# A change to a kernel

A Trainium2 kernel in raw Bass. Each change is traced through the code before it is run; then its result is given, and at the end why.

## The inputs

From the reference program:

~~~python
kernel_name = 'mk_dlrm_tower_d1_rec_r8_6d1f04'
~~~

The reference program's inputs, by name, type and shape:

~~~text
r_dense_features: float32 [2048, 128]
ids: int32 [2048, 26]
tbl_0: float32 [1250, 128]
tbl_1: float32 [125000, 128]
tbl_2: float32 [1000, 128]
tbl_3: float32 [1250, 128]
tbl_4: float32 [12500, 128]
tbl_5: float32 [1000, 128]
tbl_6: float32 [1000, 128]
tbl_7: float32 [12500, 128]
tbl_8: float32 [12500, 128]
tbl_9: float32 [1250, 128]
tbl_10: float32 [1000, 128]
tbl_11: float32 [1250, 128]
tbl_12: float32 [12500, 128]
tbl_13: float32 [1000, 128]
tbl_14: float32 [1000, 128]
tbl_15: float32 [12500, 128]
tbl_16: float32 [1250, 128]
tbl_17: float32 [12500, 128]
tbl_18: float32 [1250, 128]
tbl_19: float32 [12500, 128]
tbl_20: float32 [1000, 128]
tbl_21: float32 [1250, 128]
tbl_22: float32 [1000, 128]
tbl_23: float32 [1000, 128]
tbl_24: float32 [1000, 128]
tbl_25: float32 [1250, 128]
W_top1: float32 [607, 512]
b_top1: float32 [512]
W_top2: float32 [512, 256]
b_top2: float32 [256]
W_top3: float32 [256, 1]
~~~

## The kernel

This version passes the check below.

~~~python
from contextlib import ExitStack
import concourse.bass as bass
from concourse import mybir
ALU = mybir.AluOpType
ACT = mybir.ActivationFunctionType
F32 = mybir.dt.float32
BF16 = mybir.dt.bfloat16
F32R = mybir.dt.float32r
I32 = mybir.dt.int32
U32 = mybir.dt.uint32
P = 128
BATCH = 2048
DIM = 128
TABLES = 26
FEATS = TABLES + 1
FEATS_PAD = 32
LEFT = FEATS - 1
PAIRS = FEATS * (FEATS - 1) // 2
H1, H2 = 512, 256
TILES = BATCH // P
DUOS = TILES // 2
COLS = 2 * P
LANES = 4
QT = P // LANES
QD = 2 * QT
QB = 4
DOT_BANKS = QT // QB
PICK_SETS = [(5, 6), (13, 14), (23, 24)]
PICKED = [f for s in PICK_SETS for f in s]
SETS = len(PICK_SETS)
PICKS = len(PICKED)
PICK_ROWS = 1000
PICK_CHUNKS = 8
PICK_K = PICK_ROWS // PICK_CHUNKS
PARTS = 2
HIGH_BITS = -(1 << 12)
GATHERED = [f for f in range(TABLES) if f not in PICKED]
SLOTS = [0] + [f + 1 for f in GATHERED]
ROW_BUFS = 4
TB = 4
FEAT_BATCHES = -(-len(SLOTS) // TB)
TURN_BATCHES = -(-(LEFT // 2) // TB)
PCHUNKS = 3
PK = PAIRS // PCHUNKS
L1_STEP = TURN_BATCHES + PCHUNKS
L2_STEP = L1_STEP + H1 // P
L3_STEP = L2_STEP + H2 // P
TAIL_STEPS = L3_STEP + 1
PICK_PIECES = 4
BUILD_PIECES = 4
assert PK * PCHUNKS == PAIRS and PICK_K * PICK_CHUNKS == PICK_ROWS
assert FEAT_BATCHES % 2 == 0 and TAIL_STEPS % 2 == 0 and LEFT % 2 == 0
def runs(features):
    found = []
    for at, f in enumerate(features):
        if found and f == found[-1][1] + found[-1][2]:
            found[-1][2] += 1
        else:
            found.append([at, f, 1])
    return found
def pair_base(b):
    return b * (FEATS - 1) - b * (b - 1) // 2
def build(nc, dense, ids, tables, W1, b1, W2, b2, W3, out):
    with ExitStack() as ctx:
        def sb(name, shape, dt=F32):
            return ctx.enter_context(nc.sbuf_tensor(name, shape, dt))
        def ps(name, shape):
            return ctx.enter_context(nc.psum_tensor(name, shape, F32))
        def sem(name):
            return ctx.enter_context(nc.semaphore(name))
        idx = sb("idx", [P, ROW_BUFS, TABLES], I32)
        rows = sb("rows", [P, ROW_BUFS, len(SLOTS), DIM])
        feats = sb("feats", [P, 2, P, FEATS_PAD])
        dots = sb("dots", [P, LEFT, QD])
        pairs = sb("pairs", [QD, LANES, PAIRS])
        pairs_t = sb("pairs_t", [PK, PCHUNKS, COLS])
        dense_t = sb("dense_t", [P, 2, LANES, 2, QT])
        h1 = sb("h1", [P, H1 // P, COLS])
        h2 = sb("h2", [P, H2 // P, COLS])
        narrow = sb("narrow", [P, BATCH])
        y = narrow[FEATS_PAD:FEATS_PAD + 1, :]
        ids_t = narrow[0:2 * PICKS, 0:BATCH // 2].bitcast(BF16)
        spread = narrow[0:2 * PICKS, BATCH // 2:BATCH // 2 + PICKS * P // 2].bitcast(BF16).rearrange("k (t p) -> k t p", t=PICKS)
        ident = sb("ident", [P, P])
        w1_dense = sb("w1_dense", [P, H1])
        w1_dense2 = h1[:, 0:2, :].rearrange("p c s -> p (c s)")
        w1_pairs = sb("w1_pairs", [PK, PCHUNKS, H1])
        w2 = sb("w2", [P, H1 // P, H2])
        w3 = sb("w3", [P, H2 // P])
        bias1 = sb("bias1", [P, H1 // P])
        bias2 = sb("bias2", [P, H2 // P])
        parts = sb("parts", [PICK_K, PICKS, PARTS, PICK_CHUNKS, DIM], F32R)
        onehot = sb("onehot", [PICK_K, 2, PICK_CHUNKS, 2 * COLS], F32R)
        stage = [feats[0:PICK_K, 0, n * QT:(n + 1) * QT, :].rearrange("k (c s) f -> k c (s f)", c=PICK_CHUNKS) for n in range(2)]
        high = [feats[0:PICK_K, 1, n * QT:(n + 1) * QT, :].rearrange("k (c s) f -> k c (s f)", c=PICK_CHUNKS) for n in range(2)]
        spare = dots[:, :, :].rearrange("p b q -> p (b q)")
        ids_all = spare[:, 0:TILES * TABLES].bitcast(I32).rearrange("p (t f) -> p t f", t=TILES)
        spare = spare[:, TILES * TABLES:]
        ids_hl = spare[:, 0:TILES * 2 * PICKS].rearrange("p (t f) -> p t f", t=TILES)
        ids_hi = spare[:, TILES * 2 * PICKS:TILES * 3 * PICKS].bitcast(BF16)[:, 0:TILES * PICKS].rearrange("p (t f) -> p t f", t=TILES)
        row_int = sb("row_int", [P, PICK_CHUNKS], I32)
        row_of = sb("row_of", [P, PICK_CHUNKS])
        feat_ps = [ps(f"feat_ps{k}", [P, TB, P]) for k in range(2)]
        dot_ps = [ps(f"dot_ps{k}", [P, QB, P]) for k in range(2)]
        tail_ps = [ps(f"tail_ps{k}", [P, TB, P]) for k in range(2)]
        ids_ps = ps("ids_ps", [P, 2 * COLS])
        pick_ps = ps("pick_ps", [P, 2, COLS])
        idx_in = [sem(f"idx_in{i}") for i in range(ROW_BUFS)]
        dense_in = [sem(f"dense_in{i}") for i in range(ROW_BUFS)]
        rows_in = [sem(f"rows_in{i}") for i in range(ROW_BUFS)]
        sp_passed = sem("sp_passed")
        pool_passed = sem("pool_passed")
        pe_passed = sem("pe_passed")
        w1_in = sem("w1_in")
        w1p_in = sem("w1p_in")
        w2_in = sem("w2_in")
        small_in = sem("small_in")
        ids_in = sem("ids_in")
        table_in = [sem(f"table_in{k}") for k in range(2)]
        ident_zero = sem("ident_zero")
        ident_ready = sem("ident_ready")
        spread_zero = sem("spread_zero")
        spread_half = sem("spread_half")
        spread_ready = sem("spread_ready")
        row_int_ready = sem("row_int_ready")
        row_of_ready = sem("row_of_ready")
        feats_zero = sem("feats_zero")
        w1_summed = sem("w1_summed")
        ids_hi_ready = sem("ids_hi_ready")
        ids_hl_ready = sem("ids_hl_ready")
        ids_turned = sem("ids_turned")
        ids_t_ready = sem("ids_t_ready")
        high_ready = sem("high_ready")
        high_cut = sem("high_cut")
        low_cut = sem("low_cut")
        feat_done = sem("feat_done")
        dot_done = sem("dot_done")
        tail_done = sem("tail_done")
        spread_done = sem("spread_done")
        pick_done = sem("pick_done")
        feat_out = [sem("feat_out_dve"), sem("feat_out_act")]
        dot_out = sem("dot_out")
        tail_out = [sem("tail_out_act"), sem("tail_out_dve")]
        onehot_ready = sem("onehot_ready")
        pick_out = sem("pick_out")
        y_out = sem("y_out")
        y_v = y.rearrange("o (u i q j) -> o u j i q", u=DUOS, i=2, j=LANES)
        ids_v = ids.rearrange("(g i p) f -> p g i f", p=P, i=ROW_BUFS)
        dense_v = dense.rearrange("(g i p) d -> p g i d", p=P, i=ROW_BUFS)
        block = ctx.enter_context(nc.Block())
        @block.sync
        def _(sp):
            def load_tile(g, i):
                sp.dma_start(idx[:, i, :], ids_v[:, g, i, :] if isinstance(g, int) else
                             ids_v[:, bass.ds(g, 1), i, :].rearrange("p g f -> p (g f)")).then_inc(idx_in[i], 16)
                sp.dma_start(rows[:, i, 0, :], dense_v[:, g, i, :] if isinstance(g, int) else
                             dense_v[:, bass.ds(g, 1), i, :].rearrange("p g d -> p (g d)")).then_inc(dense_in[i], 16)
            def load_table(n):
                if n >= 2:
                    sp.wait_ge(low_cut, n - 1)
                sp.dma_start(stage[n % 2], tables[PICKED[n]].rearrange("(k c) d -> k c d", c=PICK_CHUNKS)
                             ).then_inc(table_in[n % 2], 16)
            load_tile(0, 0)
            sp.dma_start(ids_all, ids.rearrange("(t p) f -> p t f", p=P)).then_inc(ids_in, 16)
            load_table(0)
            load_table(1)
            for i in range(1, ROW_BUFS):
                load_tile(0, i)
            for n in range(2, PICKS):
                load_table(n)
            sp.dma_start(w1_pairs[:, :, :], W1[DIM:DIM + PAIRS, :].rearrange("(c k) n -> k c n", c=PCHUNKS)).then_inc(w1p_in, 16)
            sp.dma_start(w2[:, :, :], W2.rearrange("(c k) n -> k c n", k=P)).then_inc(w2_in, 16)
            with sp.Fori(1, TILES // ROW_BUFS) as g:
                for i in range(ROW_BUFS):
                    sp.wait_ge(feat_done, g * (ROW_BUFS * FEAT_BATCHES) + (i + 1 - ROW_BUFS) * FEAT_BATCHES)
                    sp.sem_inc(sp_passed, 1)
                    load_tile(g, i)
            sp.wait_ge(tail_out[1], DUOS * (TAIL_STEPS // 2) + 1)
            sp.dma_start(out.rearrange("(o s) one -> o (s one)", o=1), y).then_inc(y_out, 16)
            sp.wait_ge(y_out, 16)
        @block.gpsimd
        def _(pool):
            def gather_tile(i):
                for slot, f in enumerate(GATHERED):
                    pool.indirect_dma_start(
                        out=rows[:, i, 1 + slot, :], out_offset=None, in_=tables[f][:, :],
                        in_offset=bass.IndirectOffsetOnAxis(ap=idx[:, i, f:f + 1].bitcast(U32), axis=0),
                    ).then_inc(rows_in[i], 16)
            nc.gpsimd.memset(ident[:, :], 0.0).then_inc(ident_zero, 1)
            nc.gpsimd.memset(spread, 0.0).then_inc(spread_zero, 1)
            nc.gpsimd.iota(row_int[:, :], pattern=[[1, PICK_CHUNKS]], base=0, channel_multiplier=PICK_CHUNKS
                           ).then_inc(row_int_ready, 1)
            pool.wait_ge(ident_zero, 1)
            nc.gpsimd.affine_select(out=ident[:, :], in_=ident[:, :], compare_op=ALU.not_equal, fill=1.0,
                                    base=0, pattern=[[-1, P]], channel_multiplier=1).then_inc(ident_ready, 1)
            for part, before, after in ((0, spread_zero, spread_half), (1, spread_half, spread_ready)):
                pool.wait_ge(before, 1)
                nc.gpsimd.affine_select(out=spread, in_=spread, compare_op=ALU.not_equal, fill=1.0,
                                        base=-part * PICKS, pattern=[[-1, PICKS], [0, P]], channel_multiplier=1
                                        ).then_inc(after, 1)
            for i in range(ROW_BUFS):
                pool.wait_ge(idx_in[i], 16)
                gather_tile(i)
            with pool.Fori(1, TILES // ROW_BUFS) as g:
                for i in range(ROW_BUFS):
                    pool.wait_ge(idx_in[i], (g + 1) * 16)
                    pool.wait_ge(feat_done, g * (ROW_BUFS * FEAT_BATCHES) + (i + 1 - ROW_BUFS) * FEAT_BATCHES)
                    pool.sem_inc(pool_passed, 1)
                    gather_tile(i)
        @block.tensor
        def _(pe):
            def feat_batch(g, buf, b):
                if b == 0:
                    pe.wait_ge(dense_in[buf], (g + 1) * 16)
                    pe.wait_ge(rows_in[buf], (g + 1) * (16 * len(GATHERED)))
                n = buf * FEAT_BATCHES + b
                pe.wait_ge(feat_out[b % 2], g * (ROW_BUFS * FEAT_BATCHES // 2) + n // 2 + 1)
                for s in range(b * TB, min(b * TB + TB, len(SLOTS))):
                    mm = pe.transpose(feat_ps[b % 2][:, s % TB, :], rows[:, buf, s, :], ident[:, :])
                mm.then_inc(feat_done, 1)
            def dot_tile(g, duo, i, next_tile):
                buf = 2 * duo + i
                pe.wait_ge(feat_out[0], g * (ROW_BUFS * FEAT_BATCHES // 2) + (buf + 1) * (FEAT_BATCHES // 2) + 1)
                pe.wait_ge(feat_out[1], g * (ROW_BUFS * FEAT_BATCHES // 2) + (buf + 1) * (FEAT_BATCHES // 2) + 1)
                pe.wait_ge(pick_out, g * (2 * SETS) + (duo + 1) * SETS + 1)
                for k in range(DOT_BANKS):
                    pe.wait_ge(dot_out, g * (ROW_BUFS * DOT_BANKS) + buf * DOT_BANKS + k + 1)
                    for n in range(QB):
                        x = feats[:, i, (k * QB + n) * LANES:(k * QB + n + 1) * LANES, :]
                        mm = pe.matmul(dot_ps[k % 2][:, n, 0:LANES * LEFT], x.rearrange("d s f -> d (s f)"),
                                       x[:, :, 0:LEFT], start=True, stop=True)
                    mm.then_inc(dot_done, 1)
                    if next_tile and k < FEAT_BATCHES:
                        feat_batch(*next_tile, k)
            def spread_ids(u, before, k):
                pe.wait_ge(onehot_ready, before + k + 1)
                pe.sem_inc(pe_passed, 1)
                for t in range(2):
                    cols = slice(u * COLS, (u + 1) * COLS) if isinstance(u, int) else bass.ds(u * COLS, COLS)
                    mm = pe.matmul(ids_ps[:, t * COLS:(t + 1) * COLS], spread[:, 2 * k + t, :], ids_t[:, cols],
                                   start=True, stop=True)
                mm.then_inc(spread_done, 1)
            def pick(duo, before, k, pieces=range(PICK_PIECES)):
                for piece in pieces:
                    if piece == 0:
                        pe.wait_ge(onehot_ready, before + k + 2)
                        pe.wait_ge(pick_out, before + k + 1)
                    t, half = piece // 2, piece % 2
                    for c in range(half * PICK_CHUNKS // 2, (half + 1) * PICK_CHUNKS // 2):
                        for part in range(PARTS):
                            mm = pe.matmul(pick_ps[:, t, :], parts[:, 2 * k + t, part, c, :],
                                           onehot[:, (duo * SETS + k) % 2, c, t * COLS:(t + 1) * COLS],
                                           start=(c == 0 and part == 0), stop=(c == PICK_CHUNKS - 1 and part == PARTS - 1))
                    if piece == PICK_PIECES - 1:
                        mm.then_inc(pick_done, 1)
            def tail_free(g, duo, step):
                pe.wait_ge(tail_out[step % 2], g * TAIL_STEPS + duo * (TAIL_STEPS // 2) + step // 2 + 1)
            def tail_whole(g, duo, steps):
                pe.wait_ge(tail_out[0], g * TAIL_STEPS + duo * (TAIL_STEPS // 2) + (steps + 1) // 2 + 1)
                pe.wait_ge(tail_out[1], g * TAIL_STEPS + duo * (TAIL_STEPS // 2) + steps // 2 + 1)
            def turn(g, duo, m):
                if m == 0:
                    pe.wait_ge(dot_out, g * (ROW_BUFS * DOT_BANKS) + 2 * (duo + 1) * DOT_BANKS + 2)
                tail_free(g, duo, m)
                for h in range(m * TB, min(m * TB + TB, LEFT // 2)):
                    mm = pe.transpose(tail_ps[m % 2][:, h % TB, :], dots[:, 2 * h:2 * h + 2, :], ident[:, :])
                mm.then_inc(tail_done, 1)
            def turn_back(g, duo, c):
                if c == 0:
                    tail_whole(g, duo, TURN_BATCHES)
                m = TURN_BATCHES + c
                tail_free(g, duo, m)
                pe.sem_inc(pe_passed, 1)
                to = tail_ps[m % 2][0:PK, :, :].rearrange("p t s -> p (t s)")
                for j in range(LANES):
                    mm = pe.transpose(to[:, j * QD:(j + 1) * QD], pairs[:, j, c * PK:(c + 1) * PK], ident[0:QD, 0:QD])
                mm.then_inc(tail_done, 1)
            def layer1(g, duo):
                tail_whole(g, duo, L1_STEP)
                for n in range(H1 // P):
                    m = L1_STEP + n
                    tail_free(g, duo, m)
                    to, cols = tail_ps[m % 2][:, 0:2, :], slice(n * P, (n + 1) * P)
                    pe.matmul(to, w1_dense[:, cols], dense_t[:, duo, :, :, :].rearrange("d j i q -> d (j i q)"), start=True, stop=False)
                    for c in range(PCHUNKS):
                        mm = pe.matmul(to, w1_pairs[:, c, cols], pairs_t[:, c, :], start=False, stop=(c == PCHUNKS - 1))
                    mm.then_inc(tail_done, 1)
            def layer2(g, duo):
                tail_whole(g, duo, L2_STEP)
                for n in range(H2 // P):
                    m = L2_STEP + n
                    for c in range(H1 // P):
                        mm = pe.matmul(tail_ps[m % 2][:, 0:2, :], w2[:, c, n * P:(n + 1) * P], h1[:, c, :],
                                       start=(c == 0), stop=(c == H1 // P - 1))
                    mm.then_inc(tail_done, 1)
            def layer3(g, duo):
                tail_whole(g, duo, L3_STEP)
                for c in range(H2 // P):
                    mm = pe.matmul(tail_ps[L3_STEP % 2][0:1, 0:2, :], w3[:, c:c + 1], h2[:, c, :],
                                   start=(c == 0), stop=(c == H2 // P - 1))
                mm.then_inc(tail_done, 1)
            def step(g, duo, ahead):
                u, other, before = g * 2 + duo + 1, 1 - duo, g * (2 * SETS) + (duo + 1) * SETS
                def picks(k, *pieces):
                    if ahead:
                        pick(other, before, k, pieces)
                if ahead:
                    spread_ids(u, before, 0)
                dot_tile(g, duo, 0, (g, 2 * duo + 1))
                if ahead:
                    spread_ids(u, before, 1)
                dot_tile(g, duo, 1, (g + duo, 2 * other) if ahead else None)
                if ahead:
                    spread_ids(u, before, 2)
                picks(0, 0, 1)
                turn(g, duo, 0)
                turn(g, duo, 1)
                picks(0, 2)
                turn(g, duo, 2)
                turn(g, duo, 3)
                picks(0, 3)
                turn_back(g, duo, 0)
                turn_back(g, duo, 1)
                picks(1, 0)
                turn_back(g, duo, 2)
                picks(1, 1, 2)
                layer1(g, duo)
                picks(1, 3)
                layer2(g, duo)
                picks(2, 0, 1, 2, 3)
                layer3(g, duo)
            pe.sem_inc(pick_done, 2)
            pe.wait_ge(ident_ready, 1)
            pe.wait_ge(ids_hl_ready, 2)
            for m in range(TILES // TB):
                if m >= 2:
                    pe.wait_ge(ids_t_ready, m - 1)
                for t in range(TB):
                    mm = pe.transpose(tail_ps[m % 2][0:2 * PICKS, t, :], ids_hl[:, m * TB + t, :], ident[:, :])
                mm.then_inc(ids_turned, 1)
            pe.wait_ge(ids_t_ready, TILES // TB)
            pe.wait_ge(spread_ready, 1)
            spread_ids(0, 0, 0)
            for k in range(SETS):
                if k + 1 < SETS:
                    spread_ids(0, 0, k + 1)
                pe.wait_ge(high_cut, 2 * (k + 1))
                pe.wait_ge(low_cut, 2 * (k + 1))
                pick(0, 0, k)
            pe.wait_ge(feats_zero, 1)
            pe.wait_ge(w1_summed, 1)
            pe.wait_ge(w1p_in, 16)
            pe.wait_ge(w2_in, 16)
            pe.wait_ge(small_in, 48)
            for b in range(FEAT_BATCHES):
                feat_batch(0, 0, b)
            with pe.Fori(0, DUOS // 2 - 1) as g:
                step(g, 0, True)
                step(g, 1, True)
            step(DUOS // 2 - 1, 0, True)
            step(DUOS // 2 - 1, 1, False)
        def feat_views(i, b):
            features = SLOTS[b * TB:b * TB + TB]
            for at, f, n in runs(features):
                yield feats[:, i, :, f:f + n].rearrange("d s f -> d f s"), feat_ps[b % 2][:, at:at + n, :]
        def dot_views(i, k, j):
            at, low = i * QT + k * QB, FEATS_PAD * j
            return (dots[low:low + FEATS_PAD, :, at:at + QB],
                    dot_ps[k % 2][low:low + FEATS_PAD, :, j * LEFT:(j + 1) * LEFT].rearrange("a n b -> a b n"))
        def turn_views(m):
            for b in range(2 * m * TB, min(2 * m * TB + 2 * TB, LEFT)):
                low = QD * (b % 2)
                src = tail_ps[m % 2][low:low + QD, (b // 2) % TB, :].rearrange("p (j a) -> p j a", j=LANES)
                yield pairs[:, :, pair_base(b):pair_base(b) + LEFT - b], src[:, :, b + 1:FEATS]
        def turn_back_views(m):
            return pairs_t[:, m - TURN_BATCHES, :], tail_ps[m % 2][0:PK, 0:2, :].rearrange("p t s -> p (t s)")
        def layer_views(m):
            src = tail_ps[m % 2][:, 0:2, :].rearrange("p t s -> p (t s)")
            if m < L2_STEP:
                n = m - L1_STEP
                return h1[:, n, :], src, bias1[:, n:n + 1]
            n = m - L2_STEP
            return h2[:, n, :], src, bias2[:, n:n + 1]
        @block.vector
        def _(dve):
            def features(g, buf, b):
                dve.wait_ge(feat_done, g * (ROW_BUFS * FEAT_BATCHES) + buf * FEAT_BATCHES + b + 1)
                i = buf % 2
                if b == 0:
                    nc.vector.tensor_copy(dense_t[:, buf // 2, :, i, :], feat_ps[0][:, 0, :].rearrange("d (q j) -> d j q", j=LANES))
                for to, src in feat_views(i, b):
                    last = nc.vector.tensor_copy(to, src)
                last.then_inc(feat_out[0], 1)
            def build_onehot(duo, before, k, chunks=range(PICK_CHUNKS)):
                for c in chunks:
                    if c == 0:
                        dve.wait_ge(spread_done, before + k + 1)
                        dve.wait_ge(pick_done, before + k + 1)
                    last = nc.vector.tensor_scalar(onehot[:, (duo * SETS + k) % 2, c, :], ids_ps[0:PICK_K, :],
                                                   row_of[0:PICK_K, c:c + 1], None, ALU.is_equal)
                    if c == PICK_CHUNKS - 1:
                        last.then_inc(onehot_ready, 1)
            def tail(g, duo, m):
                dve.wait_ge(tail_done, g * (2 * TAIL_STEPS) + duo * TAIL_STEPS + m + 1)
                if m < TURN_BATCHES:
                    for to, src in turn_views(m):
                        last = nc.vector.tensor_copy(to, src)
                elif m < L1_STEP:
                    last = nc.vector.tensor_copy(*turn_back_views(m))
                elif m < L3_STEP:
                    to, src, bias = layer_views(m)
                    last = nc.vector.tensor_scalar(to, src, bias, 0.0, ALU.add, ALU.max)
                else:
                    u = g * 2 + duo
                    to = y_v[:, u, :, :, :] if isinstance(u, int) else \
                        y_v[:, bass.ds(u, 1), :, :, :].rearrange("o u j i q -> o (u j) i q")
                    src = tail_ps[m % 2][0:1, 0:2, :].rearrange("o t s -> o (t s)")
                    last = nc.vector.tensor_copy(to, src.rearrange("o (j i q) -> o j i q", j=LANES, i=2))
                last.then_inc(tail_out[1], 1)
            def step(g, duo, ahead):
                other, before = 1 - duo, g * (2 * SETS) + (duo + 1) * SETS
                for i, follows in ((0, (g, 2 * duo + 1)), (1, (g + duo, 2 * other) if ahead else None)):
                    for b in range(0, FEAT_BATCHES, 2):
                        if follows:
                            features(*follows, b)
                        if ahead:
                            build_onehot(other, before, i, range(b * PICK_CHUNKS // FEAT_BATCHES, (b + 2) * PICK_CHUNKS // FEAT_BATCHES))
                for m in range(1, TAIL_STEPS, 2):
                    tail(g, duo, m)
                    piece = (m - TURN_BATCHES + 1) // 2
                    if ahead and 0 <= piece < BUILD_PIECES:
                        build_onehot(other, before, 2, range(piece * PICK_CHUNKS // BUILD_PIECES, (piece + 1) * PICK_CHUNKS // BUILD_PIECES))
            for s in (feat_out[0], tail_out[1], onehot_ready):
                dve.sem_inc(s, 1)
            dve.wait_ge(row_int_ready, 1)
            nc.vector.tensor_copy(row_of[:, :], row_int[:, :]).then_inc(row_of_ready, 1)
            dve.wait_ge(ids_in, 16)
            for k, (f, _) in enumerate(PICK_SETS):
                last = nc.vector.tensor_copy(ids_hi[:, :, 2 * k:2 * k + 2], ids_all[:, :, f:f + 2])
            last.then_inc(ids_hi_ready, 1)
            dve.wait_ge(ids_hi_ready, 1)
            nc.vector.tensor_copy(ids_hl[:, :, 0:PICKS], ids_hi[:, :, :]).then_inc(ids_hl_ready, 1)
            for k, (f, _) in enumerate(PICK_SETS):
                last = nc.vector.tensor_tensor(ids_hl[:, :, PICKS + 2 * k:PICKS + 2 * k + 2], ids_all[:, :, f:f + 2],
                                               ids_hi[:, :, 2 * k:2 * k + 2], ALU.subtract)
            last.then_inc(ids_hl_ready, 1)
            for m in range(TILES // TB):
                dve.wait_ge(ids_turned, m + 1)
                nc.vector.tensor_copy(ids_t[:, m * TB * P:(m + 1) * TB * P],
                                      tail_ps[m % 2][0:2 * PICKS, :, :].rearrange("p t s -> p (t s)")).then_inc(ids_t_ready, 1)
            dve.wait_ge(row_of_ready, 1)
            for k in range(SETS):
                build_onehot(0, 0, k)
                for n in (2 * k, 2 * k + 1):
                    dve.wait_ge(table_in[n % 2], 16 * (k + 1))
                    if k:
                        dve.wait_ge(high_cut, n - 1)
                        dve.wait_ge(low_cut, n - 1)
                    nc.vector.tensor_scalar(high[n % 2].bitcast(I32), stage[n % 2].bitcast(I32), HIGH_BITS, None,
                                            ALU.bitwise_and).then_inc(high_ready, 1)
                for n in (2 * k, 2 * k + 1):
                    dve.wait_ge(high_ready, n + 1)
                    nc.vector.tensor_tensor(parts[:, n, 1, :, :], stage[n % 2], high[n % 2], ALU.subtract).then_inc(low_cut, 1)
            dve.wait_ge(low_cut, PICKS)
            dve.wait_ge(high_cut, PICKS)
            nc.vector.memset(feats[:, :, :, FEATS:FEATS_PAD], 0.0).then_inc(feats_zero, 1)
            dve.wait_ge(w1_in, 32)
            nc.vector.tensor_tensor(w1_dense[:, :], w1_dense[:, :], w1_dense2, ALU.add).then_inc(w1_summed, 1)
            for b in range(0, FEAT_BATCHES, 2):
                features(0, 0, b)
            with dve.Fori(0, DUOS // 2 - 1) as g:
                step(g, 0, True)
                step(g, 1, True)
            step(DUOS // 2 - 1, 0, True)
            step(DUOS // 2 - 1, 1, False)
        @block.scalar
        def _(act):
            def features(g, buf, b):
                act.wait_ge(feat_done, g * (ROW_BUFS * FEAT_BATCHES) + buf * FEAT_BATCHES + b + 1)
                for to, src in feat_views(buf % 2, b):
                    last = nc.scalar.copy(to, src)
                last.then_inc(feat_out[1], 1)
            def tile_dots(g, duo, i, next_tile):
                for k in range(DOT_BANKS):
                    act.wait_ge(dot_done, g * (ROW_BUFS * DOT_BANKS) + (2 * duo + i) * DOT_BANKS + k + 1)
                    for j in range(LANES):
                        last = nc.scalar.copy(*dot_views(i, k, j))
                    last.then_inc(dot_out, 1)
                    if next_tile and k < FEAT_BATCHES and k % 2 == 1:
                        features(*next_tile, k)
            def picked(before, k):
                act.wait_ge(pick_done, before + k + 3)
                f = 1 + PICK_SETS[k][0]
                nc.scalar.copy(feats[:, :, :, f:f + 2].rearrange("d i s f -> d f i s"),
                               pick_ps[:, :, :].rearrange("d f (i s) -> d f i s", i=2)).then_inc(pick_out, 1)
            def tail(g, duo, *steps):
                for m in steps:
                    act.wait_ge(tail_done, g * (2 * TAIL_STEPS) + duo * TAIL_STEPS + m + 1)
                    if m < TURN_BATCHES:
                        for to, src in turn_views(m):
                            last = nc.scalar.copy(to, src)
                    elif m < L1_STEP:
                        last = nc.scalar.copy(*turn_back_views(m))
                    else:
                        to, src, bias = layer_views(m)
                        last = nc.scalar.activation(to, src, ACT.Relu, bias=bias)
                    last.then_inc(tail_out[0], 1)
            def step(g, duo, ahead):
                before = g * (2 * SETS) + (duo + 1) * SETS
                tile_dots(g, duo, 0, (g, 2 * duo + 1))
                tile_dots(g, duo, 1, (g + duo, 2 - 2 * duo) if ahead else None)
                tail(g, duo, 0, 2)
                if ahead:
                    picked(before, 0)
                tail(g, duo, 4, 6, 8, 10)
                if ahead:
                    picked(before, 1)
                tail(g, duo, 12)
                if ahead:
                    picked(before, 2)
            act.dma_start(w1_dense[:, :], W1[0:DIM, :]).then_inc(w1_in, 16)
            act.dma_start(w1_dense2, W1[DIM + PAIRS:, :]).then_inc(w1_in, 16)
            with nc.allow_non_contiguous_dma(reason="1024 words of biases and of the last layer"):
                act.dma_start(bias1[:, :], b1.rearrange("(c p) -> p c", p=P)).then_inc(small_in, 16)
                act.dma_start(bias2[:, :], b2.rearrange("(c p) -> p c", p=P)).then_inc(small_in, 16)
                act.dma_start(w3[:, :], W3.rearrange("(c p) one -> p (c one)", p=P)).then_inc(small_in, 16)
            for s, n in ((feat_out[1], 1), (dot_out, 2), (tail_out[0], 1), (pick_out, 1)):
                act.sem_inc(s, n)
            for n in range(PICKS):
                act.wait_ge(high_ready, n + 1)
                nc.scalar.copy(parts[:, n, 0, :, :], high[n % 2]).then_inc(high_cut, 1)
            act.wait_ge(feats_zero, 1)
            for k in range(SETS):
                picked(0, k)
            for b in range(1, FEAT_BATCHES, 2):
                features(0, 0, b)
            with act.Fori(0, DUOS // 2 - 1) as g:
                step(g, 0, True)
                step(g, 1, True)
            step(DUOS // 2 - 1, 0, True)
            step(DUOS // 2 - 1, 1, False)
_TABLE_NAMES = [f"tbl_{f}" for f in range(TABLES)]
def kernel(**inputs):
    import numpy as _np
    import concourse.bacc as _bacc
    from concourse.bass_utils import run_bass_kernel_spmd as _run
    nc = _bacc.Bacc("TRN2", target_bir_lowering=False, num_devices=1)
    arrays, d = {}, {}
    for name in ["r_dense_features", "ids", *_TABLE_NAMES, "W_top1", "b_top1", "W_top2", "b_top2", "W_top3"]:
        a = _np.ascontiguousarray(inputs[name])
        arrays["in_" + name] = a
        d[name] = nc.dram_tensor("in_" + name, a.shape, mybir.dt.from_np(a.dtype), kind="ExternalInput").ap()
    out = nc.dram_tensor("out_y", (BATCH, 1), F32, kind="ExternalOutput").ap()
    build(nc, d["r_dense_features"], d["ids"], [d[t] for t in _TABLE_NAMES], d["W_top1"], d["b_top1"], d["W_top2"],
          d["b_top2"], d["W_top3"], out)
    return _run(nc, [arrays], core_ids=[0]).results[0]["out_y"]
~~~

## The check

Each version is built for the chip and then run in the instruction-level simulator with its race detector on. The run must end, and the outputs must be finite and agree with the reference within bounds. A version can fail by a data race, a semaphore race, a deadlock, NaN or inf, wrong values, a read of memory that it has not written, or a refusal by the build. The simulator fills memory that was never written with NaN and refuses most reads of bytes that still belong to an earlier tile. The race detector takes semaphore waits and drains, with what follows from them, as order. Queue order serves between TensorE's matmuls and transposes, except in the row-tile case below; on another engine it does not order a compute instruction's write after an earlier compute instruction's read, whatever the distance. It also counts as data races, when nothing orders them, two engines on one PSUM bank and 32-partition quadrant, reads included; two matmuls from different row tiles of one tiling mode into one bank and quadrant; and two Pool instructions in which different Q7 cores both read or both write the same 16 partitions, the cores being counted from each operand's start partition. A wait on an engine's compute instruction covers its earlier compute instructions. Most reads of SBUF or PSUM bytes last written under another tensor's name are refused, padding included.

## Change 1, to the kernel above

~~~diff
--- before.py
+++ after.py
@@ -25,6 +25,7 @@
 QD = 2 * QT
 QB = 4
 DOT_BANKS = QT // QB
+STAT = (LANES - 1) * FEATS_PAD + LEFT
 PICK_SETS = [(5, 6), (13, 14), (23, 24)]
 PICKED = [f for s in PICK_SETS for f in s]
 SETS = len(PICK_SETS)
@@ -47,6 +48,7 @@
 L3_STEP = L2_STEP + H2 // P
 TAIL_STEPS = L3_STEP + 1
 PICK_PIECES = 4
+DVE_CHUNKS = 4
 BUILD_PIECES = 4
 assert PK * PCHUNKS == PAIRS and PICK_K * PICK_CHUNKS == PICK_ROWS
 assert FEAT_BATCHES % 2 == 0 and TAIL_STEPS % 2 == 0 and LEFT % 2 == 0
@@ -91,8 +93,10 @@
         bias2 = sb("bias2", [P, H2 // P])
         parts = sb("parts", [PICK_K, PICKS, PARTS, PICK_CHUNKS, DIM], F32R)
         onehot = sb("onehot", [PICK_K, 2, PICK_CHUNKS, 2 * COLS], F32R)
-        stage = [feats[0:PICK_K, 0, n * QT:(n + 1) * QT, :].rearrange("k (c s) f -> k c (s f)", c=PICK_CHUNKS) for n in range(2)]
-        high = [feats[0:PICK_K, 1, n * QT:(n + 1) * QT, :].rearrange("k (c s) f -> k c (s f)", c=PICK_CHUNKS) for n in range(2)]
+        scratch = [feats[0:PICK_K, n // 4, n % 4 * QT:(n % 4 + 1) * QT, :].rearrange("k (c s) f -> k c (s f)", c=PICK_CHUNKS)
+                   for n in range(8)]
+        stage, high = scratch[0:PICKS], scratch[PICKS:PICKS + 2]
+        apart = [h1[0:PICK_K, 2:4, :].rearrange("k c s -> k (c s)"), h2[0:PICK_K, 0:2, :].rearrange("k c s -> k (c s)")]
         spare = dots[:, :, :].rearrange("p b q -> p (b q)")
         ids_all = spare[:, 0:TILES * TABLES].bitcast(I32).rearrange("p (t f) -> p t f", t=TILES)
         spare = spare[:, TILES * TABLES:]
@@ -100,6 +104,7 @@
         ids_hi = spare[:, TILES * 2 * PICKS:TILES * 3 * PICKS].bitcast(BF16)[:, 0:TILES * PICKS].rearrange("p (t f) -> p t f", t=TILES)
         row_int = sb("row_int", [P, PICK_CHUNKS], I32)
         row_of = sb("row_of", [P, PICK_CHUNKS])
+        minus_row = sb("minus_row", [P, PICK_CHUNKS])
         feat_ps = [ps(f"feat_ps{k}", [P, TB, P]) for k in range(2)]
         dot_ps = [ps(f"dot_ps{k}", [P, QB, P]) for k in range(2)]
         tail_ps = [ps(f"tail_ps{k}", [P, TB, P]) for k in range(2)]
@@ -116,7 +121,7 @@
         w2_in = sem("w2_in")
         small_in = sem("small_in")
         ids_in = sem("ids_in")
-        table_in = [sem(f"table_in{k}") for k in range(2)]
+        table_in = [sem(f"table_in{n}") for n in range(PICKS)]
         ident_zero = sem("ident_zero")
         ident_ready = sem("ident_ready")
         spread_zero = sem("spread_zero")
@@ -124,6 +129,9 @@
         spread_ready = sem("spread_ready")
         row_int_ready = sem("row_int_ready")
         row_of_ready = sem("row_of_ready")
+        minus_row_ready = sem("minus_row_ready")
+        apart_ready = sem("apart_ready")
+        act_onehot_ready = sem("act_onehot_ready")
         feats_zero = sem("feats_zero")
         w1_summed = sem("w1_summed")
         ids_hi_ready = sem("ids_hi_ready")
@@ -156,18 +164,13 @@
                 sp.dma_start(rows[:, i, 0, :], dense_v[:, g, i, :] if isinstance(g, int) else
                              dense_v[:, bass.ds(g, 1), i, :].rearrange("p g d -> p (g d)")).then_inc(dense_in[i], 16)
             def load_table(n):
-                if n >= 2:
-                    sp.wait_ge(low_cut, n - 1)
-                sp.dma_start(stage[n % 2], tables[PICKED[n]].rearrange("(k c) d -> k c d", c=PICK_CHUNKS)
-                             ).then_inc(table_in[n % 2], 16)
+                sp.dma_start(stage[n], tables[PICKED[n]].rearrange("(k c) d -> k c d", c=PICK_CHUNKS)).then_inc(table_in[n], 16)
             load_tile(0, 0)
             sp.dma_start(ids_all, ids.rearrange("(t p) f -> p t f", p=P)).then_inc(ids_in, 16)
-            load_table(0)
-            load_table(1)
-            for i in range(1, ROW_BUFS):
-                load_tile(0, i)
-            for n in range(2, PICKS):
+            for n in range(PICKS):
                 load_table(n)
+                if n + 1 < ROW_BUFS:
+                    load_tile(0, n + 1)
             sp.dma_start(w1_pairs[:, :, :], W1[DIM:DIM + PAIRS, :].rearrange("(c k) n -> k c n", c=PCHUNKS)).then_inc(w1p_in, 16)
             sp.dma_start(w2[:, :, :], W2.rearrange("(c k) n -> k c n", k=P)).then_inc(w2_in, 16)
             with sp.Fori(1, TILES // ROW_BUFS) as g:
@@ -227,7 +230,7 @@
                     pe.wait_ge(dot_out, g * (ROW_BUFS * DOT_BANKS) + buf * DOT_BANKS + k + 1)
                     for n in range(QB):
                         x = feats[:, i, (k * QB + n) * LANES:(k * QB + n + 1) * LANES, :]
-                        mm = pe.matmul(dot_ps[k % 2][:, n, 0:LANES * LEFT], x.rearrange("d s f -> d (s f)"),
+                        mm = pe.matmul(dot_ps[k % 2][0:STAT, n, 0:LANES * LEFT], x.rearrange("d s f -> d (s f)")[:, 1:1 + STAT],
                                        x[:, :, 0:LEFT], start=True, stop=True)
                     mm.then_inc(dot_done, 1)
                     if next_tile and k < FEAT_BATCHES:
@@ -263,7 +266,7 @@
                     pe.wait_ge(dot_out, g * (ROW_BUFS * DOT_BANKS) + 2 * (duo + 1) * DOT_BANKS + 2)
                 tail_free(g, duo, m)
                 for h in range(m * TB, min(m * TB + TB, LEFT // 2)):
-                    mm = pe.transpose(tail_ps[m % 2][:, h % TB, :], dots[:, 2 * h:2 * h + 2, :], ident[:, :])
+                    mm = pe.transpose(tail_ps[m % 2][:, h % TB, 0:STAT], dots[0:STAT, 2 * h:2 * h + 2, :], ident[0:STAT, 0:STAT])
                 mm.then_inc(tail_done, 1)
             def turn_back(g, duo, c):
                 if c == 0:
@@ -342,6 +345,7 @@
             pe.wait_ge(spread_ready, 1)
             spread_ids(0, 0, 0)
             for k in range(SETS):
+                pe.wait_ge(act_onehot_ready, k + 1)
                 if k + 1 < SETS:
                     spread_ids(0, 0, k + 1)
                 pe.wait_ge(high_cut, 2 * (k + 1))
@@ -365,13 +369,13 @@
                 yield feats[:, i, :, f:f + n].rearrange("d s f -> d f s"), feat_ps[b % 2][:, at:at + n, :]
         def dot_views(i, k, j):
             at, low = i * QT + k * QB, FEATS_PAD * j
-            return (dots[low:low + FEATS_PAD, :, at:at + QB],
-                    dot_ps[k % 2][low:low + FEATS_PAD, :, j * LEFT:(j + 1) * LEFT].rearrange("a n b -> a b n"))
+            return (dots[low:low + LEFT, :, at:at + QB],
+                    dot_ps[k % 2][low:low + LEFT, :, j * LEFT:(j + 1) * LEFT].rearrange("a n b -> a b n"))
         def turn_views(m):
             for b in range(2 * m * TB, min(2 * m * TB + 2 * TB, LEFT)):
                 low = QD * (b % 2)
                 src = tail_ps[m % 2][low:low + QD, (b // 2) % TB, :].rearrange("p (j a) -> p j a", j=LANES)
-                yield pairs[:, :, pair_base(b):pair_base(b) + LEFT - b], src[:, :, b + 1:FEATS]
+                yield pairs[:, :, pair_base(b):pair_base(b) + LEFT - b], src[:, :, b:LEFT]
         def turn_back_views(m):
             return pairs_t[:, m - TURN_BATCHES, :], tail_ps[m % 2][0:PK, 0:2, :].rearrange("p t s -> p (t s)")
         def layer_views(m):
@@ -391,14 +395,14 @@
                 for to, src in feat_views(i, b):
                     last = nc.vector.tensor_copy(to, src)
                 last.then_inc(feat_out[0], 1)
-            def build_onehot(duo, before, k, chunks=range(PICK_CHUNKS)):
+            def build_onehot(duo, before, k, chunks, final=PICK_CHUNKS - 1):
                 for c in chunks:
                     if c == 0:
                         dve.wait_ge(spread_done, before + k + 1)
                         dve.wait_ge(pick_done, before + k + 1)
                     last = nc.vector.tensor_scalar(onehot[:, (duo * SETS + k) % 2, c, :], ids_ps[0:PICK_K, :],
                                                    row_of[0:PICK_K, c:c + 1], None, ALU.is_equal)
-                    if c == PICK_CHUNKS - 1:
+                    if c == final:
                         last.then_inc(onehot_ready, 1)
             def tail(g, duo, m):
                 dve.wait_ge(tail_done, g * (2 * TAIL_STEPS) + duo * TAIL_STEPS + m + 1)
@@ -434,6 +438,7 @@
                 dve.sem_inc(s, 1)
             dve.wait_ge(row_int_ready, 1)
             nc.vector.tensor_copy(row_of[:, :], row_int[:, :]).then_inc(row_of_ready, 1)
+            nc.vector.tensor_scalar(minus_row[:, :], row_int[:, :], -1.0, None, ALU.mult).then_inc(minus_row_ready, 1)
             dve.wait_ge(ids_in, 16)
             for k, (f, _) in enumerate(PICK_SETS):
                 last = nc.vector.tensor_copy(ids_hi[:, :, 2 * k:2 * k + 2], ids_all[:, :, f:f + 2])
@@ -450,17 +455,17 @@
                                       tail_ps[m % 2][0:2 * PICKS, :, :].rearrange("p t s -> p (t s)")).then_inc(ids_t_ready, 1)
             dve.wait_ge(row_of_ready, 1)
             for k in range(SETS):
-                build_onehot(0, 0, k)
+                build_onehot(0, 0, k, range(DVE_CHUNKS), DVE_CHUNKS - 1)
                 for n in (2 * k, 2 * k + 1):
-                    dve.wait_ge(table_in[n % 2], 16 * (k + 1))
+                    dve.wait_ge(table_in[n], 16)
                     if k:
                         dve.wait_ge(high_cut, n - 1)
                         dve.wait_ge(low_cut, n - 1)
-                    nc.vector.tensor_scalar(high[n % 2].bitcast(I32), stage[n % 2].bitcast(I32), HIGH_BITS, None,
+                    nc.vector.tensor_scalar(high[n % 2].bitcast(I32), stage[n].bitcast(I32), HIGH_BITS, None,
                                             ALU.bitwise_and).then_inc(high_ready, 1)
                 for n in (2 * k, 2 * k + 1):
                     dve.wait_ge(high_ready, n + 1)
-                    nc.vector.tensor_tensor(parts[:, n, 1, :, :], stage[n % 2], high[n % 2], ALU.subtract).then_inc(low_cut, 1)
+                    nc.vector.tensor_tensor(parts[:, n, 1, :, :], stage[n], high[n % 2], ALU.subtract).then_inc(low_cut, 1)
             dve.wait_ge(low_cut, PICKS)
             dve.wait_ge(high_cut, PICKS)
             nc.vector.memset(feats[:, :, :, FEATS:FEATS_PAD], 0.0).then_inc(feats_zero, 1)
@@ -526,9 +531,22 @@
                 act.dma_start(w3[:, :], W3.rearrange("(c p) one -> p (c one)", p=P)).then_inc(small_in, 16)
             for s, n in ((feat_out[1], 1), (dot_out, 2), (tail_out[0], 1), (pick_out, 1)):
                 act.sem_inc(s, n)
-            for n in range(PICKS):
-                act.wait_ge(high_ready, n + 1)
-                nc.scalar.copy(parts[:, n, 0, :, :], high[n % 2]).then_inc(high_cut, 1)
+            act.wait_ge(minus_row_ready, 1)
+            for k in range(SETS):
+                act.wait_ge(spread_done, k + 1)
+                if k >= 2:
+                    act.wait_ge(pick_done, k + 1)
+                for c in range(DVE_CHUNKS, PICK_CHUNKS, 2):
+                    for e in (c, c + 1):
+                        nc.scalar.activation(apart[e % 2], ids_ps[0:PICK_K, :], ACT.Square, bias=minus_row[0:PICK_K, e:e + 1]
+                                             ).then_inc(apart_ready, 1)
+                    for e in (c, c + 1):
+                        act.wait_ge(apart_ready, k * (PICK_CHUNKS - DVE_CHUNKS) + e - DVE_CHUNKS + 1)
+                        last = nc.scalar.activation(onehot[:, k % 2, e, :], apart[e % 2], ACT.Relu, bias=1.0, scale=-1.0)
+                last.then_inc(act_onehot_ready, 1)
+                for n in (2 * k, 2 * k + 1):
+                    act.wait_ge(high_ready, n + 1)
+                    nc.scalar.copy(parts[:, n, 0, :, :], high[n % 2]).then_inc(high_cut, 1)
             act.wait_ge(feats_zero, 1)
             for k in range(SETS):
                 picked(0, k)
~~~

### Trace

1. The diff, in order.
- Constants: `STAT` = 3*32+26 = 122; `DVE_CHUNKS` = 4.
- Buffers: `stage` becomes six views and `high` two, over eight blocks of `feats`. `apart` is two views in `h1[:, 2:4]` and `h2[:, 0:2]`. `minus_row` is [128, 8].
- Semaphores: six `table_in`, plus `minus_row_ready`, `apart_ready` and `act_onehot_ready`.
- SP: `load_table` loses its `low_cut` wait and interleaves with `load_tile`.
- PE: the dot matmul uses 122 stationary columns starting at column 1. `turn` transposes `dots[0:STAT]`. The prologue waits on `act_onehot_ready`.
- Views: `dot_views` copies 26 rows per lane. `turn_views` shifts to `b:LEFT`.
- DVE: `build_onehot` takes `final`, the prologue builds chunks 0 to 3, and `minus_row` is produced.
- ACT: the prologue builds chunks 4 to 7 by Square then Relu.

2. Do the table buffers collide? Blocks 0 to 3 are `feats[:,0]` quarters and blocks 4 to 7 are `feats[:,1]` quarters. Stages take 0 to 5 and highs take 6 and 7. Each table has its own block, so the dropped `low_cut` wait guarded a reuse that no longer exists. Each `table_in[n]` receives one DMA and is waited on at 16. The memset of `feats` comes after `low_cut` 6 and `high_cut` 6, which cover every stage and high reader. The loads are covered by the DVE table waits. This closes.

3. Is `apart` disjoint from `w1_dense2`? `w1_dense2` is `h1[:, 0:2]`, while `apart[0]` is `h1[:, 2:4]`, 2*256 = 512 columns. `apart[1]` is 512 columns of `h2`. Both match the width of `ids_ps`. The names are the tensors' own, and step 0 rewrites them only later. Disjoint in space.

4. Is the one-hot arithmetic right? Square gives (id - row)^2, which is 0 on a match and at least 1 otherwise. Relu(1 - that) gives 1 or 0. `minus_row` is written by DVE before `minus_row_ready`, and ACT waits for 1. DVE and ACT write different chunks of `onehot`. Values are right.

5. Do the PE prologue waits fit? At k=0, `act_onehot_ready` >= 1 needs `spread_done` 1, issued by `spread_ids(0, 0, 0)` beforehand. `spread_ids(0, 0, 1)` needs `onehot_ready` 2, which is the initial 1 plus DVE's k=0 build. It overwrites `ids_ps` after both readers have signalled. At k=2, ACT waits for `pick_done` 3, which is the initial 2 plus pick 0, before reusing `onehot[:, 0]`. ACT's `high_ready` 2(k+1) comes from DVE, which needs earlier cuts and the tables, and before them `spread_done` and `pick_done` k+1 for its build. No cycle.

6. Are the two readers of `ids_ps` kept apart? `ids_ps` is [128, 512] fp32, exactly one bank. DVE does `dve.wait_ge(spread_done, before + k + 1)`, then four `tensor_scalar` reads of `ids_ps[0:PICK_K, :]`. ACT does `act.wait_ge(spread_done, k + 1)`, then Square reads of `ids_ps[0:PICK_K, :]`. Both cover partitions 0 to 124, that is, all four quadrants.

At k=0 both are released by the same `spread_done` = 1. DVE's `pick_done` 1 is met by the initial 2. ACT's `minus_row_ready` comes from a DVE instruction long before the reads. Could another wait order them? ACT waits on `high_ready` only after its own reads of that k. DVE waits on `high_cut` only after its chunks. `onehot_ready` is not waited on by ACT, and `act_onehot_ready` is not waited on by DVE.

At k=1, ACT has passed `high_ready` 2 and DVE's chunks follow its k=0 cuts; both then wait for `spread_done` 2. At k=2, both wait for `spread_done` 3 and `pick_done` 3. The pair is unordered in all three trips.

The Trainium skill's PSUM page states that any two different engines on one bank and quadrant collide, a ScalarE read with a VectorE read included. The check counts this as a data race. It stands.

7. Does ACT order its own reuse of `apart`? With c=4: Square(4) writes `apart[0]`, Square(5) writes `apart[1]`, the wait for `apart_ready` 1 precedes Relu(4) reading `apart[0]`, and the wait for 2 precedes Relu(5) reading `apart[1]`. With c=6: Square(6) writes `apart[0]` at once. The waits after Relu(4) are for `apart_ready` 2, met by Square(5), which precedes Relu(4). Relu(4) increments nothing, so its read is not covered. Queue order off TensorE does not order a write after an earlier read, so this is a second race. Between trips, `last.then_inc(act_onehot_ready, 1)` is waited on by PE, and its `spread_done` for the next k carries that order back to ACT. Only the second pair within each trip is exposed.

8. Is the shifted dot layout right? The stationary slice `[:, 1:123]` puts feature a+1 of lane j at row 32j+a. Row 96+25 = 121 is the last. The wanted pairs have feature a+1 > b, so a runs from b to 25, matching `src[:, :, b:LEFT]`, which has length 26-b. The values and starts 0, 32, 64 and 96 hold.

9. Who writes `dots` rows 26 to 31? `dot_views` now writes `low:low + LEFT`, so rows 26-31, 58-63 and 90-95 are skipped. `ids_all` and its neighbours cover only the first several hundred of the 1664 columns in those rows. `turn` reads `dots[0:STAT, 2h:2h+2, :]`, which includes rows never written in the later columns. This may be a second kind of fault, an uninitialised read, reached in the first main step, well after the prologue.

10. Space: `minus_row` adds 32 bytes per partition, and the other views alias existing tensors. The new operands are SBUF or PSUM on DVE and ACT, which both may access.

11. Weighing. The prologue comes first. The DVE and ACT reads of the `ids_ps` bank are unordered at every k and are triggered together. The `apart` overwrite is also unordered. The `dots` read comes later. The forecast is a data race, met on the first one-hot build.

Verdict before the run: it fails with a data race (chance of passing: 3 in 100).

### Result

The version failed with a data race.

~~~text
PsumBankConflict: PSUM bank conflict (core 0): DVE READ(ids_ps) and the earlier Activation READ(ids_ps) both use PSUM bank 6, partitions 0-31, and nothing orders them: the earlier instruction is Activation instruction #7 and engine DVE is only synchronized with Activation instructions through #0.
Prior Instruction I-2647 : ACT Activation out=[dt.float32@h2_set:[[512, 125], [1, 512]]] in=[dt.float32@ids_ps_set:[[512, 125], [1, 512]], dt.float32@minus_row_set+5:[[8, 125], [1, 1]], 1, 0] func=ActivationFunctionType.Square  update:S[apart_ready]++1
Current Instruction I-2245 : DVE TensorScalarPtr wait:S[pick_done]>=1 out=[dt.float32r@onehot_set:[[8192, 125], [1, 512]]] in=[dt.float32@ids_ps_set:[[512, 125], [1, 512]], dt.float32@row_of_set:[[8, 125], [1, 1]]] op0=AluOpType.is_equal reverse0=False op1=AluOpType.bypass reverse1=False apply_transpose=False is_tensor_scalar_addr=False is_scalar_tensor_tensor=False is_tensor_tensor_scan=False negate_second_output=False 
~~~

## Trying a fix

Step 6 found this: Activation #7 (I-2647) is a Square reading `ids_ps`, and the DVE TensorScalarPtr (I-2245) reads bank 6 too, synchronized only through Activation #0. While both read bank 6, one engine must wait for the other. Steps 7 and 9 name further faults, in `apart` and `dots`, mended too.

~~~diff
--- before.py
+++ after.py
@@ -133,4 +133,5 @@
         apart_ready = sem("apart_ready")
         act_onehot_ready = sem("act_onehot_ready")
+        apart_free = sem("apart_free")
         feats_zero = sem("feats_zero")
         w1_summed = sem("w1_summed")
@@ -370,6 +371,7 @@
         def dot_views(i, k, j):
             at, low = i * QT + k * QB, FEATS_PAD * j
-            return (dots[low:low + LEFT, :, at:at + QB],
-                    dot_ps[k % 2][low:low + LEFT, :, j * LEFT:(j + 1) * LEFT].rearrange("a n b -> a b n"))
+            high_row = min(low + FEATS_PAD, STAT)
+            return (dots[low:high_row, :, at:at + QB],
+                    dot_ps[k % 2][low:high_row, :, j * LEFT:(j + 1) * LEFT].rearrange("a n b -> a b n"))
         def turn_views(m):
             for b in range(2 * m * TB, min(2 * m * TB + 2 * TB, LEFT)):
@@ -535,7 +537,10 @@
             for k in range(SETS):
                 act.wait_ge(spread_done, k + 1)
+                act.wait_ge(onehot_ready, k + 2)
                 if k >= 2:
                     act.wait_ge(pick_done, k + 1)
                 for c in range(DVE_CHUNKS, PICK_CHUNKS, 2):
+                    if c > DVE_CHUNKS:
+                        act.wait_ge(apart_free, k + 1)
                     for e in (c, c + 1):
                         nc.scalar.activation(apart[e % 2], ids_ps[0:PICK_K, :], ACT.Square, bias=minus_row[0:PICK_K, e:e + 1]
@@ -544,5 +549,5 @@
                         act.wait_ge(apart_ready, k * (PICK_CHUNKS - DVE_CHUNKS) + e - DVE_CHUNKS + 1)
                         last = nc.scalar.activation(onehot[:, k % 2, e, :], apart[e % 2], ACT.Relu, bias=1.0, scale=-1.0)
-                last.then_inc(act_onehot_ready, 1)
+                    last.then_inc(apart_free if c + 2 < PICK_CHUNKS else act_onehot_ready, 1)
                 for n in (2 * k, 2 * k + 1):
                     act.wait_ge(high_ready, n + 1)
~~~

`onehot_ready` reaches k + 2 after the DVE's four reads, so the Squares follow them; the tensor engine's wait on `act_onehot_ready` keeps the next trip behind both. `apart_free` rises once a trip, after the first Relu pair. The copies now fill rows 0 to 121 of `dots`, all written in `dot_ps`. The waits close no cycle, since the DVE's build needs only earlier Activation work. The untried 122-column path and one more semaphore are the remaining risks. Chance of passing: 86 in 100.

The patched version passed the check.

The run confirms that the whole patch passes; the patched version was not run on a chip. Waiting for `onehot_ready` at k + 2 cures the reported fault. It gives up the overlap of the two engines' one-hot chunks within a trip, but keeps the split. The DVE could instead wait for `act_onehot_ready` at k + 1 before its chunks. Neither the `apart` nor the `dots` hunk is proven needed; the cause's word "faults" goes further than the runs there.

## Why change 1 failed

The deciding rule is that two engines on one PSUM bank and quadrant need an order, reads included. The message and the Trainium skill's PSUM page both give it. Before the change only the DVE read `ids_ps`, and its waits with the tensor engine were enough.

A chip would be harmed if the reads overlap: that page gives the collision error and wrong data for a ScalarE read with a VectorE read.

The trace in hindsight. The forecast was right, and step 6 decided it with the reported pair. Step 9's "a second kind of fault, an uninitialised read" is not borne out by any run shown. The rows are indeed left unwritten by `dot_views` in the later columns, and they land in transposed columns outside `src[:, :, b:LEFT]`, but the patched version fills them, so its pass does not show whether this check fails on them. What the chip makes of them is not run.

Step 7's `apart` race is not in the message and not run by itself. It rests on the checker's rule for a write after an earlier read. The patched version does not have it, because `act.wait_ge(apart_free, k + 1)` now precedes the second pair of Squares.

To carry over. When a second engine is given a share of work that reads a PSUM tensor, check whether any wait orders its reads against the first engine's reads of the same bank and quadrant. One shared producer semaphore can release both together.
